# A change to a kernel

A Trainium2 kernel in raw Bass. Each change is traced through the code before it is run; then its result is given, and at the end why.

## The inputs

The reference program's inputs, by name, type and shape:

~~~text
L0_attn_inputs: float32 [32, 256, 128]
L0_attn_Wq: float32 [128, 64]
L0_attn_Wk: float32 [128, 64]
L0_attn_Wg1: float32 [128, 16]
L0_attn_Wg2: float32 [16, 64]
L0_attn_Wv: float32 [128, 128]
L0_attn_Wg: float32 [128, 128]
L0_attn_bg: float32 [128]
L0_attn_Wo: float32 [128, 128]
L0_ffn_gate_w: float32 [8, 128]
L0_ffn_w1: float32 [8, 128, 512]
L0_ffn_w2: float32 [8, 512, 128]
~~~

## The kernel

This version passes the check below. Parts that the changes do not touch are left out, as marked.

~~~python
from contextlib import ExitStack
import concourse.bass as bass
import numpy as np
from concourse import mybir
F32 = mybir.dt.float32
F32R = mybir.dt.float32r
BF16 = mybir.dt.bfloat16
I32 = mybir.dt.int32
U32 = mybir.dt.uint32
ALU = mybir.AluOpType
ACT = mybir.ActivationFunctionType
AX = mybir.AxisListType
P = 128
D = 128
# ... lines 15 to 17 left out
TOKENS = NB * L
E, F = 8, 512
# ... lines 20 to 22 left out
UNIT = 512
TL = UNIT // P
UNITS = TOKENS // UNIT
XB = 4
G = 4
TS = 256
ST = TS // P
TILES = (2 * TOKENS - E) // TS + E
REGION = TOKENS + TS
EARLY = UNITS - 3
FULL = -(-(2 * EARLY * UNIT - E * (TS - 1)) // TS)
RB = 4
DUMP = E * REGION
ROW = D + 3
F_DEST, F_EXPERT, F_DIFF = D, D + 1, D + 2
NOWHERE = 1.0e6
CG = 4
# ... lines 40 to 42 left out
class Step:
    def __init__(self, i, c, m=2):
        self.i, self.c, self.m = i, c, m
    def __add__(self, k):
        return Step(self.i, self.c + k, self.m)
    def __sub__(self, k):
        return Step(self.i, self.c - k, self.m)
    @property
    def n(self):
        return self.i * self.m + self.c
    def of(self, k):
        return self.c % k
    def turns(self, k):
        return self.i * (self.m // k) + self.c // k
    @property
    def par(self):
        return self.of(2)
    @property
    def half(self):
        return self.turns(2)
def wait(eng, sem, value):
    if isinstance(value, int) and value <= 0:
        return
    eng.wait_ge(sem, value)
def steps(eng, first, loop_from, loop_to, last, m, body):
    loop_to -= (loop_to - loop_from) % m
    for s in range(first, loop_from):
        body(Step(s // m, s % m, m), s)
    with eng.Fori(loop_from // m, loop_to // m) as i:
        for c in range(m):
            body(Step(i, c, m), None)
    for s in range(loop_to, last + 1):
        body(Step(s // m, s % m, m), s)
def has(s, k, count):
    return s is None or 0 <= s - k < count
# ... lines 78 to 80 left out
def build(nc, x, projections, setup, others, Wg2, w1, w2, out):
    with ExitStack() as ctx:
        def sb(name, shape, dt=F32):
            return ctx.enter_context(nc.sbuf_tensor(name, shape, dt))
        def sb_twice(name, rounded, shape):
            with nc.sbuf_tensor(name, shape, F32) as first:
                pass
            return first, sb(rounded, shape, F32R)
        def sem(name):
            return ctx.enter_context(nc.semaphore(name))
        rows = nc.dram_tensor("expert_rows", (DUMP + TS, ROW), F32).ap()
        ybuf = nc.dram_tensor("expert_out", (2 * TOKENS, D), F32).ap()
        ps = ctx.enter_context(nc.psum_tensor("ps", [P, 8, 512], F32))
        kbank, dbank, zbank, qbank = (ps[:, b, :] for b in range(4))
        vbank = (kbank, dbank, qbank, kbank)
        tbank, obank = ps[:, 4, :], ps[:, 5, :]
        wrows = [ps[:, 6 + t // 2, t % 2 * DE:(t % 2 + 1) * DE] for t in range(TL)]
        wbank, lbank = [w[:, 0:D] for w in wrows], [w[:, D:DE] for w in wrows]
        pbank, early_bank = obank[:, 0:TL * E], obank[:, 64:64 + E]
# ... lines 100 to 106 left out
        others_c, (cen, tri_f, iota_e, wot, wo, wogw) = columns("others_c", OTHERS)
# ... lines 108 to 111 left out
        iota_e = iota_e.rearrange("p (n e) -> p n e", e=E)
        tri_b = sb("tri_b", [P, 2, P], BF16)
# ... lines 114 to 119 left out
        w1s, w1lo = sb_twice("w1s", "w1lo", [P, E, F])
        w1hi = sb("w1hi", [P, E, F], F32R)
# ... lines 122 to 134 left out
        on = sb("on", [P, 2, UNIT])
# ... lines 136 to 146 left out
        mask = sb("mask", [P, 2, TL + 1, E], BF16)
# ... lines 148 to 150 left out
        padrow = sb("padrow", [P, ST, ROW])
        iot_i = sb("iot_i", [P, TILES], I32)
        iot = sb("iot", [P, TILES])
        padi = sb("padi", [P, E], I32)
        cnti = sb("cnti", [P, E], I32)
# ... lines 156 to 159 left out
        tge, tgs = sb("tge", [P, FULL, E]), sb("tgs", [P, FULL, E])
        used = sb("used", [P, E])
        texp = sb("texp", [P, TILES])
        trow = sb("trow", [P, TILES])
        row_i = sb("row_i", [P, TILES], I32)
        exp_i = sb("exp_i", [P, TILES], I32)
        xl = sb("xl", [P, RB, ST, ROW])
        xb = sb("xb", [P, 2, 2, TS], F32R)
        wb1 = state_r[:, 1].rearrange("p (u a) f -> p u a f", u=2)
        hb = kv[:].rearrange("p (u a) (f t) -> p u (a f) t", u=2, f=2)
        yo = sb("yo", [P, RB, ST, D])
        fsel = sb("fsel", [P, ST])
        fth = sb("fth", [P, 2, ST])
        fwd = sb("fwd", [P, ST])
        fw = sb("fw", [P, RB, ST])
        fdst = sb("fdst", [P, RB, ST], I32)
        y0 = state[:].rearrange("p u g (t d) -> p (u g) t d", d=D)
        y1 = w1s[:].rearrange("p r (t d) -> p r t d", d=D)
        cs6 = sb("cs6", [P, CG, 6])
        cmv = sb("cmv", [P, 2, CG, 2])
        cln = sb("cln", [P, CG])
# ... lines 181 to 187 stand in the diff
        setup_dve, late_dve = sem("setup_dve"), sem("late_dve")
        pool_passed, dve_passed = sem("pool_passed"), sem("dve_passed")
        wg1t_ps = sem("wg1t_ps")
        wdec_ps = sem("wdec_ps")
        k_ps, d_ps, q_ps, z_ps, v_ps = (sem(s) for s in ("k_ps", "d_ps", "q_ps", "z_ps", "v_ps"))
        k_sb, q_sb = sem("k_sb"), sem("q_sb")
        abs_sb, sexp_sb, sln_sb, lsd_sb, dec_sb, gate_sb = (
            sem(s) for s in ("abs_sb", "sexp_sb", "sln_sb", "lsd_sb", "dec_sb", "gate_sb"))
        kv_sb, scan_sb, qst_sb = sem("kv_sb"), sem("scan_sb"), sem("qst_sb")
        o_ps, osq_sb, hss_sb, hln_sb, hrs_sb, on_sb = (
            sem(s) for s in ("o_ps", "osq_sb", "hss_sb", "hln_sb", "hrs_sb", "on_sb"))
        on_t, go_sb, wo_ps = sem("on_t"), sem("go_sb"), sem("wo_ps")
        lchain, lln_sb, lrs_sb, lsh_sb, y_sb = (
            sem(s) for s in ("lchain", "lln_sb", "lrs_sb", "lsh_sb", "y_sb"))
        w1hi_sb, w1lo_sb = sem("w1hi_sb"), sem("w1lo_sb")
        gw_ps, gw_sb, wogw_ps, diff_sb = (
            sem(s) for s in ("gw_ps", "gw_sb", "wogw_ps", "diff_sb"))
        rchain, mask_sb = sem("rchain"), sem("mask_sb")
        carry_sb, pos_ps, schain, slot_sb, field_sb, ef_sb, dest_sb = (
            sem(s) for s in ("carry_sb", "pos_ps", "schain", "slot_sb", "field_sb", "ef_sb", "dest_sb"))
        scattered = [sem("scattered0"), sem("scattered1")]
        early_sb, cnt_ps, tchain, pad_sb, table_sb, padded = (
            sem(s) for s in ("early_sb", "cnt_ps", "tchain", "pad_sb", "table_sb", "padded"))
        rows_in = [sem(f"rows_in{k}") for k in range(RB)]
        bx_ps, bx_sb, bw_sb = sem("bx_ps"), sem("bx_sb"), sem("bw_sb")
        h_ps, h_sb, yo_ps, yo_sb = (sem(s) for s in ("h_ps", "h_sb", "yo_ps", "yo_sb"))
        fth_sb, fchain, field_read = sem("fth_sb"), sem("fchain"), sem("field_read")
        returned = [sem(f"returned{k}") for k in range(RB)]
        y_in = [sem(f"y_in{k}") for k in range(RC)]
        ya_ps, yr_sb, cchain, cln_sb, crs_sb, csh_sb, co_sb, cl_sb = (
            sem(s) for s in ("ya_ps", "yr_sb", "cchain", "cln_sb", "crs_sb", "csh_sb", "co_sb", "cl_sb"))
        ysum_sb, stored = sem("ysum_sb"), sem("stored")
        CONSTS = [(setup_c[:], setup), (wg2[:], Wg2), (wx[:, WK:WG + 1, :], projections), (others_c[:], others)]
        SET_UP = 6 + G
# ... lines 222 to 227 stand in the diff
        def _(sp):
            def load_x(s, k):
                if not has(k, 0, UNITS):
                    return
                wait(sp, wo_ps, s.n - XB + 1)
                sp.dma_start(xs[:, s.of(XB)], x[bass.ds(s.n, 1)].rearrange("u p n -> (u p) n")).then_inc(x_in[s.of(XB)], 16)
            load_x(Step(0, 0, XB), 0)
            for dst, src in CONSTS:
# ... lines 236 to 242 stand in the diff
            sp.dma_start(rows[DUMP:DUMP + TS, :].rearrange("(p t) d -> p t d", p=P), padrow[:]).then_inc(dump_in, 16)
            steps(sp, XB, XB, UNITS, UNITS - 1, XB, load_x)
            def load_rows(s, k):
                if not has(k, 0, TILES):
                    return
                wait(sp, bx_ps, s.n - RB + 1)
                wait(sp, field_read, s.n - RB + 1)
                at = sp.value_load(row_i[0:1, bass.ds(s.n, 1)], min_val=0, max_val=DUMP)
                sp.dma_start(xl[:, s.of(RB)], rows[bass.ds(at, TS), :].rearrange("(p t) d -> p t d", p=P)
                             ).then_inc(rows_in[s.of(RB)], 16)
# ... lines 253 to 264 stand in the diff
            sp.wait_ge(dump_in, 16)
            sp.wait_ge(table_sb, 4)
            steps(sp, FULL, -(-FULL // RB) * RB, TILES, TILES - 1, RB, load_rows)
            for r, q in enumerate(returned):
                sp.wait_ge(q, len(range(r, TILES, RB)) * ST * 16)
            yv = ybuf.rearrange("(c p t) d -> c p (t d)", c=2, p=P)
            def load_y(s):
                if s < GROUPS:
                    wait(sp, ya_ps if s > RC else yr_sb, max(s - RC, 1) if s >= RC else 0)
                    for c, buf in enumerate((y0, y1)):
                        sp.dma_start(buf[:, s % RC].rearrange("p t d -> p (t d)"),
                                     yv[c, :, s * CG * D:(s + 1) * CG * D]).then_inc(y_in[s % RC], 16)
            def store(s):
                sp.wait_ge(co_sb, (s + 1) * (CG - 1))
                sp.wait_ge(cl_sb, s + 1)
                sp.dma_start(out[:, s * CG:(s + 1) * CG, :], yres[:, s * CG:(s + 1) * CG, 0:D]).then_inc(stored, 16)
# ... lines 281 to 285 left out
            sp.wait_ge(stored, GROUPS * 16)
        @block.gpsimd
        def _(pool):
            nc.gpsimd.memset(padrow[:, :, 0:D], 0.0).then_inc(setup_pool, 1)
# ... lines 290 to 292 left out
            nc.gpsimd.iota(iot_i[:], [[1, TILES]], base=0, channel_multiplier=0).then_inc(setup_pool, 1)
            nc.gpsimd.iota(dest_i[:], [[1, TT]], base=TOKENS // 2, channel_multiplier=TT).then_inc(setup_pool, 1)
            def scatter(s):
                pool.wait_ge(y_sb, (s + 1) * TL)
                pool.wait_ge(field_sb, s + 1)
                pool.wait_ge(ef_sb, s + 1)
                pool.wait_ge(dest_sb, 1)
                pool.wait_ge(slot_sb, s + 1)
                settle(pool)
                for t in range(TL):
                    for c in range(2):
                        m = 2 * t + c
# ... lines 305 to 310 stand in the diff
                if not has(k, 2, TILES):
                    return
                s = s - 2
                pool.wait_ge(yo_sb, (s.n + 1) * ST)
                settle(pool)
                for t in range(ST):
                    pool.indirect_dma_start(
                        out=ybuf, out_offset=bass.IndirectOffsetOnAxis(ap=fdst[:, s.of(RB), t:t + 1], axis=0),
                        in_=yo[:, s.of(RB), t, :], in_offset=None, bounds_check=2 * TOKENS - 1,
                        oob_is_err=False).then_inc(returned[s.of(RB)], 16)
            steps(pool, *SB, give_back)
            for s in range(GROUPS):
                last = yres[:, s * CG + CG - 1, 0:D]
                pool.wait_ge(csh_sb, s + 1)
                nc.gpsimd.tensor_scalar(last, last, crs[:, s % 2, CG - 1:CG], csh[:, s % 2, CG - 1:CG],
                                        ALU.mult, ALU.add).then_inc(cl_sb, 1)
        @block.scalar
        def _(act):
            nc.scalar.preload_act_table_set("natural_log_exp_and_others")
            act.wait_ge(const_in, 16 * len(CONSTS))
            def softplus_in(s, k):
# ... lines 332 to 335 left out
                nc.scalar.activation(soft[:], dbank, ACT.Abs).then_inc(abs_sb, 1)
# ... lines 337 to 343 left out
            def copy_k(s, k):
                if has(k, 0, UNITS):
                    act.wait_ge(k_ps, s.n + 1)
                    wait(act, kv_sb, (s.n - 1) * G)
                    nc.scalar.activation(ks[:, s.par], kbank, ACT.Copy, scale=DK ** -0.5).then_inc(k_sb, 1)
            def decay_exp(s, k):
# ... lines 350 to 352 left out
                wait(act, scan_sb, (s.n - 1) * G)
# ... lines 354 to 356 left out
            def gates(s, k):
                if has(k, 0, UNITS):
# ... lines 359 to 361 left out
                    nc.scalar.activation(gate[:, s.par], zbank, ACT.Silu, bias=bgc).then_inc(gate_sb, 1)
                    nc.scalar.preload_act_table_set("natural_log_exp_and_others")
            def copy_q(s, k):
                if has(k, 0, UNITS):
                    act.wait_ge(q_ps, s.n + 1)
                    wait(act, qst_sb, (s.n - 1) * G)
                    nc.scalar.activation(qs[:, s.par], qbank, ACT.Copy).then_inc(q_sb, 1)
# ... lines 369 to 382 left out
            def layer_root(s, k):
                if has(k, 0, UNITS):
                    act.wait_ge(lchain, (s.n + 1) * 8)
                    wait(act, y_sb, s.n * TL)
                    root(mv[:, :, 1], lln[:], lrs[:], eps[:, 0:1], lln_sb, lrs_sb, s.n)
            def layer_apply(s, k):
                if not has(k, 0, UNITS):
                    return
                act.wait_ge(lsh_sb, s.n + 1)
                for t in range(TL):
                    nc.scalar.activation(yres[:, bass.ds(s.n * TL + t, 1), 0:D].rearrange("p a d -> p (a d)"),
# ... lines 394 to 400 stand in the diff
                    return
                act.wait_ge(rchain, s.n * 9 + 8)
                nc.scalar.activation(yres[:, bass.ds(s.n * TL, TL), F_EXPERT], i8[:, :, 0], ACT.Copy
                                     ).then_inc(ef_sb, 1)
            act.wait_ge(setup_dve, SET_UP)
            for stage in (copy_k, softplus_in, copy_q, softplus):
                stage(Step(0, 0, XB), 0)
            def body(s, k):
                k1, k2, kn = (None,) * 3 if k is None else (k - 1, k - 2, k + 1)
                row_fields(s - 2, k2)
                decay_exp(s, k)
                square(s - 1, k1)
                layer_apply(s - 2, k2)
                head_root(s - 1, k1)
                copy_k(s + 1, kn)
# ... lines 416 to 423 stand in the diff
            last, before = Step(UNITS // XB - 1, XB - 1, XB), Step(UNITS // XB - 1, XB - 2, XB)
            row_fields(before, UNITS - 2)
            layer_apply(before, UNITS - 2)
            square(last, UNITS - 1)
            head_root(last, UNITS - 1)
            layer_root(last, UNITS - 1)
            row_fields(last, UNITS - 1)
            layer_apply(last, UNITS - 1)
            nc.scalar.preload_act_table(ACT.Silu)
            def silu(s, k):
                if not has(k, 0, TILES):
                    return
                for b in range(2):
                    act.wait_ge(h_ps, s.n * 2 + b + 1)
                    if b == 0:
                        wait(act, yo_ps, s.n - 1)
                    nc.scalar.activation(hb[:, s.par, 2 * b:2 * b + 2, :].rearrange("p f t -> p (f t)"),
                                         ps[:, 2 * s.par + b, :], ACT.Silu).then_inc(h_sb, 1)
            def weigh(s, k):
                if not has(k, 0, TILES):
# ... lines 444 to 447 left out
                wait(act, returned[s.of(RB)], s.turns(RB) * (ST * 16))
                for t in range(ST):
                    nc.scalar.activation(yo[:, s.of(RB), t, :], ps[:, 5 + s.par, t * D:(t + 1) * D], ACT.Copy,
                                         scale=fw[:, s.of(RB), t:t + 1]).then_inc(yo_sb, 1)
            def weight_tanh(s, k):
                if has(k, 0, TILES):
                    act.wait_ge(rows_in[s.of(RB)], (s.turns(RB) + 1) * 16)
                    wait(act, fchain, (s.n - 2) * 3 + 2)
                    nc.scalar.activation(fth[:, s.par], xl[:, s.of(RB), :, F_DIFF], ACT.Tanh, scale=0.5
                                         ).then_inc(fth_sb, 1)
            def bodyb(s, k):
# ... lines 459 to 480 left out
        def _(pe):
            pe.wait_ge(const_in, 16 * len(CONSTS))
            def turn(bank, src, tiles, done):
                for t in range(tiles):
                    mm = nc.tensor.transpose(bank[:, t * P:(t + 1) * P], src(t), idn)
                mm.then_inc(done, 1)
            def project(s, bank, w, done):
                nc.tensor.matmul(bank, wx[:, w, :], xs[:, s.of(XB)], start=True, stop=True).then_inc(done, 1)
            def keys(s, k):
                if has(k, 0, UNITS):
                    pe.wait_ge(x_in[s.of(XB)], (s.turns(XB) + 1) * 16)
                    wait(pe, kv_sb, s.n * G)
                    project(s, kbank, WK, k_ps)
            def decays(s, k):
                if has(k, 0, UNITS):
                    wait(pe, kv_sb, (s.n - 1) * G + 2)
                    project(s, dbank, WD, d_ps)
            def queries(s, k):
                if has(k, 0, UNITS):
                    wait(pe, kv_sb, (s.n - 1) * G + 3)
                    project(s, qbank, WQ, q_ps)
            def gate_inputs(s, k):
                if has(k, 0, UNITS):
                    wait(pe, gate_sb, s.n)
                    project(s, zbank, WG, z_ps)
            def values(s, k, g):
                if has(k, 0, UNITS):
                    free = (k_sb, lsd_sb, q_sb, kv_sb)[g]
                    pe.wait_ge(free, s.n * G + 1 if g == 3 else s.n + 1)
                    project(s, vbank[g], WV + g, v_ps)
            def heads(s, k):
                if not has(k, 0, UNITS):
                    return
                pe.wait_ge(qst_sb, (s.n + 1) * G)
# ... lines 515 to 522 left out
            def turn_o(s, k):
                if has(k, 0, UNITS):
                    pe.wait_ge(on_sb, s.n + 1)
                    wait(pe, go_sb, s.n)
                    turn(tbank, lambda t: on[:, s.par, t * P:(t + 1) * P], TL, on_t)
            def residual(s, k):
                if has(k, 0, UNITS):
                    wait(pe, y_sb, s.n * TL)
                    wait(pe, rchain, s.n * 9)
                    for t in range(TL):
                        nc.tensor.matmul(wrows[t], xs[:, s.of(XB), t * P:(t + 1) * P], idn_gw,
                                         start=(t % 2 == 0), stop=False, skip_group_check=True)
            def project_o(s, k):
                if not has(k, 0, UNITS):
                    return
                pe.wait_ge(go_sb, s.n + 1)
                for t in range(TL):
                    mm = nc.tensor.matmul(wrows[t], go[:, t * P:(t + 1) * P], wo_wogw,
                                          start=False, stop=(t % 2 == 1), skip_group_check=True)
                mm.then_inc(wo_ps, 1)
            def positions(s, k, pbank=pbank):
                if not has(k, 0, UNITS):
                    return
                pe.wait_ge(mask_sb, s.n + 1)
                wait(pe, carry_sb, s.n + 1)
                pe.wait_ge(late_dve, 3)
                if k is None or k < UNITS - 2:
                    pe.wait_ge(on_sb, s.n + 2)
                else:
                    pe.wait_ge(kv_sb, UNITS * G)
                    pe.wait_ge(schain, s.n)
                m = mask[:, s.par].rearrange("p t e -> p (t e)")
                nc.tensor.matmul(pbank, tri_b[:, 0, :], m[:, 0:TL * E], start=True, stop=False)
                nc.tensor.matmul(pbank, tri_b[:, 1, :], base_b[:].rearrange("p t e -> p (t e)"),
                                 start=False, stop=False)
                for t in range(1, TL):
                    nc.tensor.matmul(pbank[:, t * E:], tri_b[:, 1, :], m[:, 0:(TL - t) * E],
                                     start=False, stop=False)
                for t in range(TL):
                    mm = nc.tensor.matmul(pbank[:, t * E:(t + 1) * E], tri_b[:, 1, :], m[:, TL * E:],
                                          start=False, stop=(t == TL - 1))
                mm.then_inc(pos_ps, 1)
            nc.tensor.transpose(tbank[0:16, 0:P], wg1, idn).then_inc(wg1t_ps, 1)
            pe.wait_ge(setup_dve, 1)
            nc.tensor.matmul(obank[:, 0:HK], wg1t[:], wg2[:], start=True, stop=True).then_inc(wdec_ps, 1)
            nc.tensor.matmul(ps[:, 6, 0:E], tri_f[:, P:2 * P], gw, start=True, stop=True).then_inc(gw_ps, 1)
            pe.wait_ge(setup_dve, SET_UP)
            for stage in (keys, decays, gate_inputs, queries):
                stage(Step(0, 0, XB), 0)
            values(Step(0, 0, XB), 0, 0)
            pe.wait_ge(gw_sb, 1)
            nc.tensor.matmul(ps[:, 7, 0:E], wot, gw, start=True, stop=True).then_inc(wogw_ps, 1)
            pe.wait_ge(gw_sb, 2)
            def body(s, k):
                k1, k2, kn = (None,) * 3 if k is None else (k - 1, k - 2, k + 1)
# ... lines 578 to 580 left out
                residual(s - 1, k1)
                keys(s + 1, kn)
                if k2 == EARLY:
                    pe.wait_ge(carry_sb, EARLY + 1)
                    pe.wait_ge(on_sb, EARLY + 2)
                    nc.tensor.matmul(early_bank, tri_b[:, 1, :], mask[:, EARLY % 2, TL, :], start=True, stop=True)
                positions(s - 2, k2)
                turn_o(s - 1, k1)
                decays(s + 1, kn)
                values(s + 1, kn, 0)
                queries(s + 1, kn)
                project_o(s - 1, k1)
                gate_inputs(s + 1, kn)
                if k2 == EARLY:
# ... lines 595 to 616 stand in the diff
                pe.wait_ge(bx_sb, (s.n + 1) * 2)
                pe.wait_ge(bw_sb, s.n + 1)
                wait(pe, h_sb, (s.n - 1) * 2)
                for f in range(FT):
                    for m, (a, b) in enumerate(PARTS):
                        mm = nc.tensor.matmul(ps[:, 2 * s.par + f // 2, (f % 2) * TS:(f % 2 + 1) * TS],
                                              wb1[:, s.par, a, f * P:(f + 1) * P], xb[:, s.par, b, :],
                                              start=(m == 0), stop=(m == 2))
                    if f % 2:
                        mm.then_inc(h_ps, 1)
            def outputs(s, k):
                if not has(k, 0, TILES):
                    return
                e = pe.value_load(exp_i[0:1, bass.ds(s.n, 1)], min_val=0, max_val=E - 1)
                pe.wait_ge(h_sb, (s.n + 1) * 2)
                wait(pe, yo_sb, (s.n - 1) * ST)
                for t in range(ST):
                    for f in range(FT):
                        mm = nc.tensor.matmul(
                            ps[:, 5 + s.par, t * P:(t + 1) * P], hb[:, s.par, f, t * P:(t + 1) * P],
# ... lines 637 to 652 stand in the diff
                pe.wait_ge(y_in[s % RC], (s // RC + 1) * 32)
                wait(pe, yr_sb, s - 3)
                nc.tensor.matmul(bank, idn, y0[:, s % RC].rearrange("p t d -> p (t d)"), start=True, stop=False)
                nc.tensor.matmul(bank, idn, y1[:, s % RC].rearrange("p t d -> p (t d)"), start=False, stop=True
                                 ).then_inc(ya_ps, 1)
            for s in range(1, GROUPS):
                add_up(s)
        @block.vector
        def _(dve):
# ... lines 662 to 664 left out
            v.tensor_copy(wg1t[:], tbank[0:16, 0:P]).then_inc(setup_dve, 1)
            for g in range(G):
# ... lines 667 to 670 left out
            for j in range(2):
                v.tensor_copy(wx[:, WD, j * HK:(j + 1) * HK], obank[:, 0:HK]).then_inc(setup_dve, 1)
            v.memset(dec[:].rearrange("p u (b l) -> p u b l", l=L)[:, :, :, 0:1], 0.0).then_inc(setup_dve, 1)
            v.memset(eps[:, 0:1], EPS).then_inc(setup_dve, 1)
            v.memset(eps[:, 1:2], DV * EPS).then_inc(setup_dve, 1)
            def log_sigmoid_d(s, k):
                if has(k, 0, UNITS):
# ... lines 678 to 687 stand in the diff
                        dve.wait_ge(k_sb, s.n + 1)
                    dve.wait_ge(v_ps, s.n * G + g + 1)
                    wait(dve, scan_sb, (s.n - 1) * G + g + 1)
                    v.tensor_tensor(kv[:, g], vbank[g], ks[:, s.par], ALU.mult).then_inc(kv_sb, 1)
            def scan(s, k, g):
                if has(k, 0, UNITS):
                    dve.wait_ge(kv_sb, s.n * G + g + 1)
                    dve.wait_ge(dec_sb, s.n + 1)
                    wait(dve, o_ps, s.n - 1)
                    v.tensor_tensor_scan(state[:, s.par, g], dec[:, s.par], kv[:, g], 0.0,
                                         ALU.mult, ALU.add).then_inc(scan_sb, 1)
            def product(s, k, g):
# ... lines 700 to 703 left out
                dve.wait_ge(scan_sb, s.n * G + g + 1)
                v.tensor_tensor(state[:, s.par, g], qs[:, s.par], state[:, s.par, g], ALU.mult).then_inc(qst_sb, 1)
            def head_sum(s, k):
                if has(k, 0, UNITS):
                    dve.wait_ge(osq_sb, s.n + 1)
                    wait(dve, hln_sb, s.n)
                    v.tensor_reduce(hss[:], osq[:].rearrange("p (h e) -> p h e", e=DV), AX.X, ALU.add
                                    ).then_inc(hss_sb, 1)
            def head_apply(s, k):
                if has(k, 0, UNITS):
                    dve.wait_ge(hrs_sb, s.n + 1)
                    wait(dve, on_t, s.n - 1)
                    v.scalar_tensor_tensor(out=on[:, s.par].rearrange("p (h e) -> p h e", e=DV),
                                           in0=obank.rearrange("p (h e) -> p h e", e=DV), scalar=DV ** 0.5,
                                           in1=hrs[:].unsqueeze(2).to_broadcast([P, TL * H, DV]),
                                           op0=ALU.mult, op1=ALU.mult).then_inc(on_sb, 1)
            def apply_gate(s, k):
                if has(k, 0, UNITS):
                    dve.wait_ge(on_t, s.n + 1)
                    dve.wait_ge(gate_sb, s.n + 1)
                    wait(dve, wo_ps, s.n)
                    v.tensor_tensor(go[:], tbank, gate[:, s.par], ALU.mult).then_inc(go_sb, 1)
# ... lines 726 to 738 left out
            def layer_shift(s, k):
                if has(k, 0, UNITS):
                    dve.wait_ge(lrs_sb, s.n + 1)
                    wait(dve, y_sb, s.n * TL)
                    v.scalar_tensor_tensor(out=lsh[:], in0=mv[:, :, 0], scalar=-1.0, in1=lrs[:],
                                           op0=ALU.mult, op1=ALU.mult).then_inc(lsh_sb, 1)
# ... lines 745 to 752 left out
            def top_experts(s, k):
# ... lines 754 to 760 left out
                v.tensor_tensor(diff[:], m8[:, :, 1], m8[:, :, 0], ALU.subtract).then_inc(diff_sb, 1)
# ... lines 762 to 774 left out
            def masks(s, k):
# ... lines 776 to 778 left out
                v.tensor_tensor(mask[:, s.par, 0:TL], oneh[:, :, 0, :], oneh[:, :, 1, :], ALU.add).then_inc(mask_sb, 1)
            def mask_sums(s, k):
# ... lines 781 to 783 left out
                dve.wait_ge(carry_sb, s.n + 1)
                wait(dve, pos_ps, s.n)
                with nc.allow_low_precision(reason="counts up to TT are exact"):
                    v.tensor_reduce(mask[:, 1 - s.par, TL, :], mask[:, s.par].rearrange("p t e -> p e t"), AX.X,
                                    ALU.add).then_inc(carry_sb, 1)
            def slot_terms(s, k, pbank=pbank):
                if has(k, 0, UNITS):
                    dve.wait_ge(pos_ps, s.n + 1)
                    v.tensor_tensor(sprod[:], oneh[:], pbank.rearrange("p (t e) -> p t e", e=E).unsqueeze(2
                                    ).to_broadcast([P, TL, 2, E]), ALU.mult).then_inc(schain, 1)
            def slots(s, k):
                if not has(k, 0, UNITS):
                    return
                dve.wait_ge(schain, s.n + 1)
                if k is None or k >= 2:
                    dve.wait_ge(scattered[s.par], s.half * (TL * 2 * 16))
                with nc.allow_low_precision(reason="whole numbers"):
                    v.tensor_reduce(slot[:, s.par], sprod[:].rearrange("p t c e -> p (t c) e"), AX.X, ALU.add
                                    ).then_inc(slot_sb, 1)
            dve.wait_ge(gw_ps, 1)
            v.scalar_tensor_tensor(out=gw, in0=ps[:, 6, 0:E], scalar=-1.0 / D, in1=gw, op0=ALU.mult, op1=ALU.add
                                   ).then_inc(gw_sb, 1)
            v.memset(mask[:, 0, TL, :], 0.0).then_inc(carry_sb, 1)
            v.tensor_copy(tri_b[:].rearrange("p a q -> p (a q)"), tri_f).then_inc(late_dve, 1)
            dve.wait_ge(setup_pool, 6)
            v.tensor_copy(iot[:], iot_i[:]).then_inc(late_dve, 1)
            v.tensor_scalar(base_b[:], iota_e[:, 1:2, :].to_broadcast([P, TL, E]), 1.0 / P, None, ALU.mult
# ... lines 811 to 813 left out
            v.tensor_copy(wogw, ps[:, 7, 0:E]).then_inc(gw_sb, 1)
            def body(s, k):
                k1, k2, kn = (None,) * 3 if k is None else (k - 1, k - 2, k + 1)
                log_sigmoid_d(s, k)
                one_hots(s - 2, k2)
                keys_values(s, k, 0)
                layer_shift(s - 2, k2)
                scan(s, k, 0)
                head_sum(s - 1, k1)
                keys_values(s, k, 1)
                masks(s - 2, k2)
                keys_values(s, k, 2)
                keys_values(s, k, 3)
                head_apply(s - 1, k1)
                scan(s, k, 1)
                product(s, k, 0)
                scan(s, k, 2)
                row_diff(s - 2, k2)
                slot_terms(s - 2, k2)
# ... lines 833 to 838 stand in the diff
                product(s, k, 3)
# ... lines 840 to 849 stand in the diff
                ins.then_inc(tchain, 1)
                dve.wait_ge(tchain, n[0])
            def blocks(lift):
                link(v.tensor_scalar(cnts[:], cnti[:], TS.bit_length() - 1, None, ALU.arith_shift_right))
                link(v.tensor_copy(ntf[:], cnts[:]))
                if lift:
                    link(v.tensor_tensor(ntf[:], ntf[:], used[:], ALU.subtract))
                link(v.tensor_tensor_scan(tend[:], iota_e[:, 2, :], ntf[:], 0.0, ALU.mult, ALU.add))
                link(v.scalar_tensor_tensor(out=tstep[:], in0=ntf[:], scalar=-float(TS), in1=iota_e[:, 3, :],
                                            op0=ALU.mult, op1=ALU.add))
            def passed(tiles):
                over_t, over_e = (lambda a: a.unsqueeze(1).to_broadcast([P, tiles, E]),
                                  lambda a: a.unsqueeze(2).to_broadcast([P, tiles, E]))
                link(v.tensor_tensor(tge[:, 0:tiles], over_e(iot[:, 0:tiles]), over_t(tend[:]), ALU.is_ge))
                link(v.tensor_tensor(tgs[:, 0:tiles], tge[:, 0:tiles], over_t(tstep[:]), ALU.mult))
            def places(at, tiles):
                to = slice(at, at + tiles)
                v.tensor_reduce(texp[:, to], tge[:, 0:tiles], AX.X, ALU.add).then_inc(tchain, 1)
                n[0] += 1
                link(v.tensor_reduce(trow[:, to], tgs[:, 0:tiles], AX.X, ALU.add))
                link(v.scalar_tensor_tensor(out=trow[:, to], in0=iot[:, 0:tiles], scalar=float(TS), in1=trow[:, to],
                                            op0=ALU.mult, op1=ALU.add))
            def ranges(at, tiles):
                to = slice(at, at + tiles)
                v.tensor_scalar(row_i[:, to], trow[:, to], float(DUMP), None, ALU.min).then_inc(table_sb, 1)
                v.tensor_scalar(exp_i[:, to], texp[:, to], float(E - 1), None, ALU.min).then_inc(table_sb, 1)
            last, before = Step(UNITS // XB - 1, XB - 1, XB), Step(UNITS // XB - 1, XB - 2, XB)
            one_hots(before, UNITS - 2)
            masks(before, UNITS - 2)
# ... lines 879 to 917 stand in the diff
                    blocks(True)
                    link(v.scalar_tensor_tensor(out=tstep[:, 0:E - 1], in0=used[:, 1:E], scalar=float(TS),
                                                in1=tstep[:, 0:E - 1], op0=ALU.mult, op1=ALU.add))
                    link(v.scalar_tensor_tensor(out=tstep[:, 0:E - 1], in0=used[:, 0:E - 1], scalar=-float(TS),
                                                in1=tstep[:, 0:E - 1], op0=ALU.mult, op1=ALU.add))
                if k == 2:
                    passed(rest)
                if k == 3:
                    places(FULL, rest)
                if k == 4:
                    link(v.tensor_scalar(used[:, 0:1], used[:, 0:1], float(TS), None, ALU.mult))
# ... lines 929 to 952 stand in the diff
                dve.wait_ge(rows_in[s.of(RB)], (s.turns(RB) + 1) * 16)
                wait(dve, field_read, s.n)
                v.tensor_scalar(fsel[:], xl[:, s.of(RB), :, F_EXPERT], texp[:, bass.ds(s.n, 1)], 0.5, ALU.is_equal,
                                ALU.subtract).then_inc(fchain, 1)
                dve.wait_ge(fchain, s.n * 3 + 1)
                dve.wait_ge(fth_sb, s.n + 1)
                v.tensor_tensor(fwd[:], fsel[:], fth[:, s.par], ALU.mult).then_inc(fchain, 1)
                dve.wait_ge(fchain, s.n * 3 + 2)
                wait(dve, yo_sb, (s.n - RB + 1) * ST)
                wait(dve, returned[s.of(RB)], s.turns(RB) * (ST * 16))
                v.tensor_scalar(fw[:, s.of(RB)], fwd[:], -1.0, 0.5, ALU.mult, ALU.add).then_inc(fchain, 1)
# ... lines 964 to 971 stand in the diff
                copy_weights(s + 1, kn)
                fields(s, k)
                late_table(k)
            steps(dve, 0, 8, TILES - 1, TILES + 1, RB, bodyb)
            def final_add(s):
                if s >= GROUPS:
                    return
                group = yres[:, s * CG:(s + 1) * CG, 0:D]
                if s == 0:
                    dve.wait_ge(y_in[0], 32)
                    v.tensor_tensor(y0[:, 0], y0[:, 0], y1[:, 0], ALU.add).then_inc(ysum_sb, 1)
                    dve.wait_ge(ysum_sb, 1)
                    v.tensor_tensor(group, group, y0[:, 0], ALU.add).then_inc(yr_sb, 1)
                else:
                    dve.wait_ge(ya_ps, s)
                    v.tensor_tensor(group, ps[:, s % 4, :].rearrange("p (t d) -> p t d", d=D), group, ALU.add).then_inc(yr_sb, 1)
            def final_stats(s):
# ... lines 989 to 993 left out
                for t in range(CG):
                    v.bn_stats(cs6[:, t, :], yres[:, s * CG + t, 0:D]).then_inc(cchain, 1)
# ... lines 996 to 1054 left out
~~~

## The check

Each version is built for the chip and then run in the instruction-level simulator with its race detector on. The run must end, and the outputs must be finite and agree with the reference within bounds. A version can fail by a data race, a semaphore race, a deadlock, NaN or inf, wrong values, a read of memory that it has not written, or a refusal by the build. The simulator fills memory that was never written with NaN and refuses most reads of bytes that still belong to an earlier tile.

## Change 1, to the kernel above

~~~diff
--- before.py
+++ after.py
@@ -181,7 +181,7 @@
         crs = sb("crs", [P, 2, CG])
         csh = sb("csh", [P, 2, CG])
         const_in = sem("const_in")
-        expert_in = sem("expert_in")
+        w1_in, expert_in = sem("w1_in"), sem("expert_in")
         dump_in = sem("dump_in")
         x_in = [sem(f"x_in{k}") for k in range(XB)]
         setup_pool = sem("setup_pool")
@@ -222,6 +222,8 @@
         SA = (0, XB, UNITS - 2, UNITS - 1, XB)
         SB = (0, 4, TILES - 1, TILES + 1, RB)
         block = ctx.enter_context(nc.Block())
+        def turned_bank(s, k):
+            return ps[:, 3 - k if k in (0, 1) else 4 + 3 * s.par, :]
         def settle(eng):
             eng.sem_inc(pool_passed if eng is nc.gpsimd else dve_passed, 1)
         @block.sync
@@ -236,7 +238,7 @@
                 sp.dma_start(dst, src).then_inc(const_in, 16)
             for k in range(1, XB):
                 load_x(Step(0, k, XB), k)
-            sp.dma_start(w1s[:], w1.rearrange("e d f -> d e f")).then_inc(expert_in, 16)
+            sp.dma_start(w1s[:], w1.rearrange("e d f -> d e f")).then_inc(w1_in, 16)
             for e in range(E):
                 sp.dma_start(w2s[:, e], w2[e].rearrange("(t p) d -> p t d", p=P)).then_inc(expert_in, 16)
             sp.wait_ge(setup_pool, 4)
@@ -253,12 +255,14 @@
             for n, q in enumerate(scattered):
                 sp.wait_ge(q, len(range(n, EARLY, 2)) * TL * 2 * 16)
             sp.wait_ge(table_sb, 2)
-            steps(sp, 0, RB, FULL, FULL - 1, RB, load_rows)
-            sp.wait_ge(pad_sb, 1)
+            for k in range(RB):
+                load_rows(Step(0, k, RB), k)
+            sp.wait_ge(pad_sb, 2)
             for e in range(E):
                 at = sp.value_load(padi[0:1, e:e + 1], min_val=0, max_val=DUMP - TS)
                 sp.dma_start(rows[bass.ds(at, TS), :].rearrange("(p t) d -> p t d", p=P),
                              padrow[:]).then_inc(padded, 16)
+            steps(sp, RB, RB, FULL, FULL - 1, RB, load_rows)
             for q in scattered:
                 sp.wait_ge(q, UNITS // 2 * TL * 2 * 16)
             sp.wait_ge(padded, 16 * E)
@@ -305,6 +309,10 @@
                         pool.indirect_dma_start(
                             out=rows, out_offset=bass.IndirectOffsetOnAxis(ap=slot[:, s % 2, m:m + 1], axis=0),
                             in_=yres[:, s * TL + t, :], in_offset=None).then_inc(scattered[s % 2], 16)
+            for e in range(0, E, 2):
+                pool.wait_ge(w1hi_sb, e // 2 + 1)
+                nc.gpsimd.tensor_tensor(w1lo[:, e:e + 2, :], w1s[:, e:e + 2, :], w1hi[:, e:e + 2, :].bitcast(F32),
+                                        ALU.subtract).then_inc(w1lo_sb, 1)
             for s in range(UNITS):
                 scatter(s)
             def give_back(s, k):
@@ -394,7 +402,7 @@
                                          wbank[t], ACT.Identity, bias=lsh[:, t:t + 1], scale=lrs[:, t:t + 1]
                                          ).then_inc(y_sb, 1)
             def split_lead(e):
-                act.wait_ge(expert_in, 16 * (1 + E))
+                act.wait_ge(w1_in, 16)
                 nc.scalar.activation(w1hi[:, e:e + 2, :], w1s[:, e:e + 2, :], ACT.Copy).then_inc(w1hi_sb, 1)
             def row_fields(s, k):
                 if not has(k, 0, UNITS):
@@ -416,8 +424,9 @@
                 gates(s, k)
                 softplus_in(s + 1, kn)
                 copy_q(s + 1, kn)
-                if k is not None and UNITS - E // 2 <= k < UNITS:
-                    split_lead(2 * (k - UNITS + E // 2))
+                if k in (1, 2):
+                    for e in range((k - 1) * E // 2, k * E // 2, 2):
+                        split_lead(e)
                 softplus(s + 1, kn)
                 layer_root(s - 1, k1)
             steps(act, *SA, body)
@@ -595,22 +604,12 @@
                     pe.wait_ge(early_sb, 1)
                 heads(s, k)
             steps(pe, *SA, body)
-            last, before = Step(UNITS // XB - 1, XB - 1, XB), Step(UNITS // XB - 1, XB - 2, XB)
-            positions(before, UNITS - 2, kbank[:, 0:TL * E])
-            residual(last, UNITS - 1)
-            turn_o(last, UNITS - 1)
-            project_o(last, UNITS - 1)
-            positions(last, UNITS - 1, kbank[:, 0:TL * E])
-            pe.wait_ge(carry_sb, UNITS + 1)
-            nc.tensor.matmul(dbank[:, 0:E], tri_b[:, 1, :], mask[:, UNITS % 2, TL, :], start=True, stop=True
-                             ).then_inc(cnt_ps, 1)
-            pe.wait_ge(y_sb, UNITS * TL)
             PARTS = ((0, 0), (1, 0), (0, 1))
             def turn_rows(s, k):
                 if has(k, 0, TILES):
                     pe.wait_ge(rows_in[s.of(RB)], (s.turns(RB) + 1) * 16)
                     wait(pe, bx_sb, (s.n - 1) * 2)
-                    turn(ps[:, 4 + 3 * s.par, :], lambda t: xl[:, s.of(RB), t, 0:D], ST, bx_ps)
+                    turn(turned_bank(s, k), lambda t: xl[:, s.of(RB), t, 0:D], ST, bx_ps)
             def hidden(s, k):
                 if not has(k, 0, TILES):
                     return
@@ -637,16 +636,32 @@
                             w2s[:, bass.ds(e, 1), f, :].rearrange("p a d -> p (a d)"),
                             start=(f == 0), stop=(f == FT - 1))
                 mm.then_inc(yo_ps, 1)
-            pe.wait_ge(table_sb, 2)
+            last, before = Step(UNITS // XB - 1, XB - 1, XB), Step(UNITS // XB - 1, XB - 2, XB)
+            positions(before, UNITS - 2, kbank[:, 0:TL * E])
+            residual(last, UNITS - 1)
+            turn_o(last, UNITS - 1)
+            pe.wait_ge(gate_sb, UNITS)
+            pe.wait_ge(kv_sb, UNITS * G)
             turn_rows(Step(0, 0, RB), 0)
+            project_o(last, UNITS - 1)
+            hidden(Step(0, 0, RB), 0)
+            turn_rows(Step(0, 1, RB), 1)
+            positions(last, UNITS - 1)
+            pe.wait_ge(carry_sb, UNITS + 1)
+            nc.tensor.matmul(early_bank, tri_b[:, 1, :], mask[:, UNITS % 2, TL, :], start=True, stop=True
+                             ).then_inc(cnt_ps, 1)
             def bodyb(s, k):
                 k1, kn = (None,) * 2 if k is None else (k - 1, k + 1)
+                if k == 1:
+                    pe.wait_ge(pad_sb, 2)
+                if k == 2:
+                    pe.wait_ge(y_sb, UNITS * TL)
                 turn_rows(s + 1, kn)
                 hidden(s, k)
                 if k == FULL:
                     pe.wait_ge(table_sb, 4)
                 outputs(s - 1, k1)
-            steps(pe, 0, RB, FULL - 1, FULL + RB - 1 - (FULL - 1) % RB - 1, RB, bodyb)
+            steps(pe, 1, RB, FULL - 1, FULL + RB - 1 - (FULL - 1) % RB - 1, RB, bodyb)
             steps(pe, FULL + RB - 1 - (FULL - 1) % RB, FULL + RB - 1 - (FULL - 1) % RB, TILES - 1, TILES + 1, RB, bodyb)
             def add_up(s):
                 bank = ps[:, s % 4, :]
@@ -678,10 +693,6 @@
                     dve.wait_ge(sln_sb, s.n + 1)
                     v.scalar_tensor_tensor(out=soft[:], in0=dbank, scalar=0.0, in1=soft[:], op0=ALU.min,
                                            op1=ALU.subtract).then_inc(lsd_sb, 1)
-            def split_rest(e):
-                dve.wait_ge(w1hi_sb, e // 2 + 1)
-                v.tensor_tensor(w1lo[:, e:e + 2, :], w1s[:, e:e + 2, :], w1hi[:, e:e + 2, :].bitcast(F32),
-                                ALU.subtract).then_inc(w1lo_sb, 1)
             def keys_values(s, k, g):
                 if has(k, 0, UNITS):
                     if g == 0:
@@ -833,6 +844,7 @@
                 if k2 == EARLY:
                     v.tensor_copy(cnti[:], early_bank).then_inc(early_sb, 1)
                 apply_gate(s - 1, k1)
+                slots(s - 2, k2)
                 scan(s, k, 3)
                 product(s, k, 1)
                 product(s, k, 2)
@@ -840,10 +852,27 @@
                 mask_sums(s - 2, k2)
                 layer_stats(s - 1, k1)
                 top_logits(s - 1, k1)
-                slots(s - 2, k2)
                 layer_aggr(s - 1, k1)
                 top_experts(s - 1, k1)
             steps(dve, *SA, body)
+            def copy_weights(s, k):
+                if not has(k, 0, TILES):
+                    return
+                e = dve.value_load(exp_i[0:1, bass.ds(s.n, 1)], min_val=0, max_val=E - 1)
+                wait(dve, h_ps, (s.n - 1) * 2)
+                v.tensor_copy(wb1[:, s.par, 0, :], w1hi[:, bass.ds(e, 1), :].rearrange("p a f -> p (a f)"))
+                v.tensor_copy(wb1[:, s.par, 1, :], w1lo[:, bass.ds(e, 1), :].rearrange("p a f -> p (a f)")
+                              ).then_inc(bw_sb, 1)
+            def split_rows(s, k):
+                if not has(k, 0, TILES):
+                    return
+                bank = turned_bank(s, k)[:, 0:TS]
+                dve.wait_ge(bx_ps, s.n + 1)
+                wait(dve, h_ps, (s.n - 1) * 2)
+                v.tensor_copy(xb[:, s.par, 0, :], bank).then_inc(bx_sb, 1)
+                dve.wait_ge(bx_sb, s.n * 2 + 1)
+                v.tensor_tensor(xb[:, s.par, 1, :], bank, xb[:, s.par, 0, :].bitcast(F32), ALU.subtract
+                                ).then_inc(bx_sb, 1)
             n = [0]
             def link(ins):
                 n[0] += 1
@@ -879,39 +908,37 @@
             layer_shift(before, UNITS - 2)
             row_diff(before, UNITS - 2)
             mask_sums(before, UNITS - 2)
-            slot_terms(before, UNITS - 2, kbank[:, 0:TL * E])
-            slots(before, UNITS - 2)
             dve.wait_ge(early_sb, 1)
             blocks(False)
             passed(FULL)
             places(0, FULL)
             ranges(0, FULL)
+            slot_terms(before, UNITS - 2, kbank[:, 0:TL * E])
+            slots(before, UNITS - 2)
+            head_sum(last, UNITS - 1)
+            dve.wait_ge(w1lo_sb, E // 2)
+            copy_weights(Step(0, 0, RB), 0)
+            head_apply(last, UNITS - 1)
             link(v.tensor_tensor(used[:], ntf[:], tend[:], ALU.subtract))
             link(v.tensor_scalar(used[:], used[:], float(FULL), 0.0, ALU.add, ALU.max))
             link(v.tensor_tensor(used[:], used[:], ntf[:], ALU.min))
-            head_sum(last, UNITS - 1)
-            split_rest(0)
-            head_apply(last, UNITS - 1)
-            split_rest(2)
             apply_gate(last, UNITS - 1)
-            split_rest(4)
+            split_rows(Step(0, 0, RB), 0)
             layer_stats(last, UNITS - 1)
             top_logits(last, UNITS - 1)
             layer_aggr(last, UNITS - 1)
             top_experts(last, UNITS - 1)
+            layer_shift(last, UNITS - 1)
             one_hots(last, UNITS - 1)
-            layer_shift(last, UNITS - 1)
             masks(last, UNITS - 1)
             row_diff(last, UNITS - 1)
             mask_sums(last, UNITS - 1)
-            slot_terms(last, UNITS - 1, kbank[:, 0:TL * E])
+            slot_terms(last, UNITS - 1)
             slots(last, UNITS - 1)
-            split_rest(6)
             dve.wait_ge(cnt_ps, 1)
-            v.tensor_tensor(padi[:], dbank[:, 0:E], iota_e[:, 1, :], ALU.add).then_inc(pad_sb, 1)
-            link(v.tensor_scalar(cnti[:], dbank[:, 0:E], float(TS - 1), None, ALU.add))
+            v.tensor_tensor(padi[:], early_bank, iota_e[:, 1, :], ALU.add).then_inc(pad_sb, 1)
+            link(v.tensor_scalar(cnti[:], early_bank, float(TS - 1), None, ALU.add).then_inc(pad_sb, 1))
             dve.wait_ge(table_sb, 2)
-            dve.wait_ge(w1lo_sb, E // 2)
             def late_table(k):
                 rest = TILES - FULL
                 if k == 1:
@@ -929,24 +956,6 @@
                     link(v.tensor_scalar(trow[:, FULL:], trow[:, FULL:], used[:, 0:1], None, ALU.add))
                     ranges(FULL, rest)
                     dve.wait_ge(table_sb, 4)
-            def copy_weights(s, k):
-                if not has(k, 0, TILES):
-                    return
-                e = dve.value_load(exp_i[0:1, bass.ds(s.n, 1)], min_val=0, max_val=E - 1)
-                wait(dve, h_ps, (s.n - 1) * 2)
-                v.tensor_copy(wb1[:, s.par, 0, :], w1hi[:, bass.ds(e, 1), :].rearrange("p a f -> p (a f)"))
-                v.tensor_copy(wb1[:, s.par, 1, :], w1lo[:, bass.ds(e, 1), :].rearrange("p a f -> p (a f)")
-                              ).then_inc(bw_sb, 1)
-            def split_rows(s, k):
-                if not has(k, 0, TILES):
-                    return
-                bank = ps[:, 4 + 3 * s.par, 0:TS]
-                dve.wait_ge(bx_ps, s.n + 1)
-                wait(dve, h_ps, (s.n - 1) * 2)
-                v.tensor_copy(xb[:, s.par, 0, :], bank).then_inc(bx_sb, 1)
-                dve.wait_ge(bx_sb, s.n * 2 + 1)
-                v.tensor_tensor(xb[:, s.par, 1, :], bank, xb[:, s.par, 0, :].bitcast(F32), ALU.subtract
-                                ).then_inc(bx_sb, 1)
             def fields(s, k):
                 if not has(k, 0, TILES):
                     return
@@ -964,8 +973,6 @@
                 v.scalar_tensor_tensor(out=fdst[:, s.of(RB)], in0=fsel[:], scalar=-float(TOKENS),
                                        in1=xl[:, s.of(RB), :, F_DEST], op0=ALU.mult, op1=ALU.add
                                        ).then_inc(field_read, 1)
-            copy_weights(Step(0, 0, RB), 0)
-            split_rows(Step(0, 0, RB), 0)
             def bodyb(s, k):
                 kn = None if k is None else k + 1
                 split_rows(s + 1, kn)
~~~

### Trace

1. The diff, in order.
- A new semaphore `w1_in` takes the `w1s` load. `expert_in` keeps the eight `w2s` loads.
- `turned_bank` puts tiles 0 and 1 in PSUM banks 3 and 2, later tiles in 4 or 7.
- SP loads four row tiles before the padding, and `pad_sb` goes to 2.
- GpSimd takes over `w1lo` before its scatters.
- ScalarE's `split_lead` moves to k = 1, 2 and waits on `w1_in`.
- PE starts tiles 0 and 1 inside the tail. The last `positions` goes to `pbank` (bank 5), and the counts go to `early_bank` (bank 5).
- PE's `bodyb` starts at 1, with waits at k = 1 and 2.
- DVE: `split_rest` goes, `slots` moves earlier, `copy_weights` and `split_rows` are defined and called earlier, and `padi` and `cnti` read `early_bank`.

2. Split of w1. `for e in range((k - 1) * E // 2, k * E // 2, 2)` gives e = 0, 2 at k = 1 and e = 4, 6 at k = 2. With k = None, `k in (1, 2)` is false. `w1hi_sb` reaches 4. GpSimd waits for 1, 2, 3, 4 before each pair. `w1lo` lies over `w1s`, but each element is read and written at its own place, and ScalarE's read of that pair is behind `w1hi_sb`. All operands are in SBUF, which GpSimd may use. DVE's `dve.wait_ge(w1lo_sb, E // 2)` precedes `copy_weights`. This part is ordered.

3. What else did the old wait cover? `act.wait_ge(expert_in, 16 * (1 + E))` waited for 144, meaning `w1s` and all eight `w2s` loads. ScalarE then raised `w1hi_sb`, DVE passed on `w1lo_sb` and `bw_sb`, and PE's `hidden` waited on `bw_sb`. So PE's read of `w2s` in `outputs` was ordered behind the loads. Now `act.wait_ge(w1_in, 16)` names only the first load.

4. Is there a replacement? `outputs` has `pe.wait_ge(h_sb, (s.n + 1) * 2)` and `wait(pe, yo_sb, (s.n - 1) * ST)`, then reads `w2s[:, bass.ds(e, 1), f, :]`. For tile 0, `h_sb` 2 comes from `silu`, behind `h_ps`, behind `bx_sb` and `bw_sb`, behind `w1lo_sb`, `w1hi_sb` and `w1_in`. No link of this chain waits on `expert_in`. SP issues the `w2s` loads before the row loads, but the Trainium skill's DMA page says that neither queue nor engine orders two DMAs; only the full semaphore count does. `const_in` says nothing of those loads. No printed line waits on `expert_in` any more. ScalarE's `bodyb` and some other lines are left out, but the diff adds no such wait to them. A left-out wait for 144 could not be met by 128. No wait on `expert_in` orders the load writes and the PE read of `w2s`.

5. Banks of the early tiles. Tile 0 turns into bank 3. `kv_sb` at `UNITS * G` shows that DVE has read `vbank[2]`, and `values` had waited on `q_sb`. Tile 1 turns into bank 2 after `gate_sb` UNITS, when the gate read of `zbank` is over. `hidden(0)` writes banks 0 and 1. DVE read `kbank` in `slot_terms(before)`, and `slots` waited for `schain` before `copy_weights` raised `bw_sb`. Clear. `hidden(1)` writes 2 and 3 after `bx_sb` 4, so both turned tiles have been read.

6. `wb1` lies over `state_r[:, 1]`, and the last unit has parity 1. `copy_weights(0)` follows `head_sum(last)`, whose `osq_sb` UNITS stands behind the heads matmuls as far as the printed `square` call shows. The lines of `square` itself are left out.

7. Deadlock in the tail? PE's `turn_o(last)` needs `on_sb` UNITS. DVE reaches `head_apply(last)` after `slots(before)`, which needs earlier scatters, and after `w1lo_sb` 4, which GpSimd gives before any scatter. `turn_rows(0)` needs `rows_in[0]`, given after `table_sb` 2 and the EARLY scatters. `project_o` needs `go_sb`, raised by `apply_gate` before `split_rows(0)` waits for `bx_ps` 1, already issued on PE. `turn_rows(1)` waits only on its row load. No cycle.

8. Bank 5 in the tail. PE: `positions(last, UNITS - 1)` writes `obank[:, 0:TL * E]` and raises `pos_ps` to UNITS. It then runs `pe.wait_ge(carry_sb, UNITS + 1)` and a matmul into `early_bank`, which is `obank[:, 64:64 + E]`, the same 2 KiB bank on all partitions. DVE: `mask_sums(last)` waits only for `pos_ps` UNITS - 1, raises `carry_sb` to UNITS + 1, and next `slot_terms(last)` waits for `pos_ps` UNITS and reads `pbank`. Does anything hold the matmul until that read ends? Its only wait is `carry_sb`, raised before `slot_terms`. Both instructions are released at about the same point. The Trainium skill's PSUM page says that a TensorE write and a VectorE read in one bank and quadrant collide even at disjoint columns. Before, these were `kbank` and `dbank`, two banks. This is an unordered pair. The values themselves survive in a plain model, since `start=True` clears bits, not data.

9. Later use of bank 5. `outputs(0)` runs at k = 1, after `pe.wait_ge(pad_sb, 2)`. The second increment is on the `cnti` read of `early_bank`, and `slot_terms` is behind `slots` and its `schain` wait. That closes. Bank 7 for tile 3 and bank 6 for `outputs(1)` come at k = 2, after `pe.wait_ge(y_sb, UNITS * TL)`.

10. Padding. SP waits for `pad_sb` 2, `padi` carries the first increment and `cnti` the second, both on DVE. SP loads tiles 0 to 3, then pads, then loads from RB. Its waits on `bx_ps` 1 and `field_read` 1 come from DVE and PE work that needs no padding. The `cnti` instruction carries increments of `pad_sb` and `tchain`; whether the builder takes two is not shown by a printed line, and nothing here says it refuses.

11. Weighing. Two suspect pairs stand. In the tail, PE writes `early_bank` while DVE's `slot_terms(last)` may read the same bank. After it, `outputs` reads `w2s` with no wait on `expert_in`. The first does not depend on a rare schedule for a race detector that follows ordering edges. Timing might put the `w2s` loads long before their use, but no wait on `expert_in` orders them. No deadlock or wrong value was found ahead of them. The forecast is a data race, most likely the bank 5 pair or the `w2s` pair.

Verdict before the run: it fails with a data race (chance of passing: 5 in 100).

### Result

The version was refused by the build.

~~~text
AssertionError: I-5975: 2 semaphore updates (pad_sb, tchain) on one instruction; bass accepts 1. The compiler would reject tchain. Put tchain on a later instruction.
  line 1059, in kernel: build(nc, out=out, **aps)
  line 675, in build: @block.vector
  line 940, in _: link(v.tensor_scalar(cnti[:], early_bank, float(TS - 1), None, ALU.add).then_inc(pad_sb, 1))
  line 879, in link: ins.then_inc(tchain, 1)
~~~

## Trying a fix

The message says that one instruction carries two updates, of pad_sb and tchain, where one is accepted. The change put .then_inc(pad_sb, 1) on the cnti tensor_scalar inside link, and link adds then_inc(tchain, 1). Step 10 left this open. Readers need proof that both padi is written and early_bank is read. Putting cnti first serves: link waits for its tchain increment, so one pad_sb increment on padi then covers both, without another semaphore, and both waits become 1. Steps 4 and 8 found two more places: outputs lacks the 128 of expert_in, and the count matmul shares bank 5 with slot_terms. A third place is that copy_weights(0) loads exp_i before DVE's table_sb wait. The patch gives each a wait; no other printed link argument carries its own increment.

~~~diff
--- before.py
+++ after.py
@@ -258,5 +258,5 @@
             for k in range(RB):
                 load_rows(Step(0, k, RB), k)
-            sp.wait_ge(pad_sb, 2)
+            sp.wait_ge(pad_sb, 1)
             for e in range(E):
                 at = sp.value_load(padi[0:1, e:e + 1], min_val=0, max_val=DUMP - TS)
@@ -649,4 +649,5 @@
             positions(last, UNITS - 1)
             pe.wait_ge(carry_sb, UNITS + 1)
+            pe.wait_ge(schain, UNITS)
             nc.tensor.matmul(early_bank, tri_b[:, 1, :], mask[:, UNITS % 2, TL, :], start=True, stop=True
                              ).then_inc(cnt_ps, 1)
@@ -654,5 +655,6 @@
                 k1, kn = (None,) * 2 if k is None else (k - 1, k + 1)
                 if k == 1:
-                    pe.wait_ge(pad_sb, 2)
+                    pe.wait_ge(pad_sb, 1)
+                    pe.wait_ge(expert_in, 16 * E)
                 if k == 2:
                     pe.wait_ge(y_sb, UNITS * TL)
@@ -917,4 +919,5 @@
             slots(before, UNITS - 2)
             head_sum(last, UNITS - 1)
+            dve.wait_ge(table_sb, 2)
             dve.wait_ge(w1lo_sb, E // 2)
             copy_weights(Step(0, 0, RB), 0)
@@ -937,6 +940,6 @@
             slots(last, UNITS - 1)
             dve.wait_ge(cnt_ps, 1)
+            link(v.tensor_scalar(cnti[:], early_bank, float(TS - 1), None, ALU.add))
             v.tensor_tensor(padi[:], early_bank, iota_e[:, 1, :], ALU.add).then_inc(pad_sb, 1)
-            link(v.tensor_scalar(cnti[:], early_bank, float(TS - 1), None, ALU.add).then_inc(pad_sb, 1))
             dve.wait_ge(table_sb, 2)
             def late_table(k):
~~~

The cnti instruction keeps only tchain, and padi alone raises pad_sb to 1 after cnti has completed. The schain wait is met by slot_terms(last), which needs only pos_ps UNITS, already raised by PE, so no cycle forms. Eight w2s loads give 128, and ranges(0, FULL) has given table_sb 2. The remaining risk is an alias or a reader in left-out lines that the earlier tiles, w1 split or copies now overtake; a pass is more likely than not. Chance of passing: 69 in 100.

The patched version passed the check.

The run confirms that the build accepts the split updates and that the check finds no fault; the patched version was not run on a chip. The patch cures the refusal and keeps the rest of the change. That each place needs its wait is not proven, and "lacks the 128" is a guess at left-out lines. The count matmul gives up its overlap with `slot_terms(last)`.

## Why change 1 failed

The rule that decides is the build's own: a compute instruction takes a single semaphore update, wherever in the code it is attached. Before the change the `cnti` line passed a bare instruction to the helper, and `padi` alone signalled the padding, so no instruction was given two. The build stopped before any race could be looked for, so the refusal says nothing of the pairs in steps 4 and 8.

The trace in hindsight. Step 10 had the place and left it open: "whether the builder takes two is not shown by a printed line, and nothing here says it refuses." That closed a suspicion on the absence of a rule, and step 11 then ranked only races. The printed code gave a clue: every other printed `link(...)` argument carries no `then_inc`, and `places` raises `tchain` by hand without `link`.

Step 8's bank 5 pair does follow from the printed lines, since `carry_sb` is raised before `slot_terms(last)`. It was not run by itself: the failing version was never built, and the patched version has the `schain` wait.

Step 4's `w2s` suspicion was stated too firmly. It rests partly on left-out lines, where a wait on `expert_in` for 128 or less could stand. Step 11 should have weighed it as a doubt, not as a pair that stands. It also did not look at `copy_weights(0)`, which now loads `exp_i` ahead of DVE's `table_sb` wait, where before it came after, though still behind the `schain` wait in `slots(before)`.

To carry over. When a change adds `.then_inc` to an instruction passed to a helper such as `link`, open the helper and count the updates on that one instruction, since bass accepts 1. Rank such a refusal above any race.
